# A change to a kernel

A Trainium2 kernel in raw Bass. Each change is traced through the code before it is run; then its result is given, and at the end why.

## The inputs

From the reference program:

~~~python
kernel_name = 'mk_rec_standalone_d1_rec_r8_160dc5'
~~~

The reference program's inputs, by name, type and shape:

~~~text
r_items: int32 [512, 50]
r_inputs: int32 [512, 50]
r_alias_inputs: int32 [512, 50]
L0_rec_item_features: float32 [12501, 128]
L0_rec_adj_row: int32 [150000]
L0_rec_adj_col: int32 [150000]
L0_rec_adj_val: float32 [150000]
L0_rec_emb: float32 [12501, 128]
L0_rec_w_1: float32 [256, 128]
L0_rec_w_2: float32 [128, 1]
L0_rec_glu1_w: float32 [128, 128]
L0_rec_glu1_b: float32 [128]
L0_rec_glu2_w: float32 [128, 128]
~~~

## The kernel

This version passes the check below. Parts that the changes do not touch are left out, as marked.

~~~python
from contextlib import ExitStack
import concourse.bass as bass
from concourse import mybir
ALU = mybir.AluOpType
ACT = mybir.ActivationFunctionType
AX_X = mybir.AxisListType.X
F32 = mybir.dt.float32
BF16 = mybir.dt.bfloat16
I32 = mybir.dt.int32
P = 128
W_K = 12.0
EPS = 1e-12
LAYERS = 2
def ge(eng, sem, value):
    if isinstance(value, int) and value <= 0:
        return
    eng.wait_ge(sem, value)
def recommender_program(nc, items, inputs, alias, features, adj_row, adj_col, adj_val, emb,
                        w_1, w_2, glu1_w, glu1_b, glu2_w, out):
    B, L = items.shape
    N, D = emb.shape
    E = adj_row.shape[0]
    BT = B // P
    BUCKET = 256
    NB = -(-N // BUCKET)
    ROWS = NB * BUCKET
    COLS = E // P
    TAIL = E - COLS * P
    C = 8
    SG = 8
    GR = -(-(COLS + 1) // (C * SG))
    R = 4
    NK = -(-(SG * C * P + NB * (R - 1)) // (R * P))
    LC = NK * R
    ECOLS = (GR * SG + 2) * C
    T = 24
    NT = -(-((E + GR * NB * (R - 1) + NB * (P - 1)) // P) // T) * T
    NST = NT // T
    Q = 4
    FAR = float(2 ** 20)
    SR, PR = 8, 4
    assert NST % 2 == 0 and SG % Q == 0 and D == P and 0 < TAIL < P and T % SR == 0 and SR % PR == 0
    LOOP = 2 * min(NST // 2 - 1, L // 2, NB // 2)
    LG = 4
    NG = -(-L // LG)
    PART = -(-NB // NG)
    NS = -(-N // 512)
    REM = N - (NS - 1) * 512
    TW = -(-NT // 3)
    with ExitStack() as ctx:
        def sb(name, shape, dt=F32):
            return ctx.enter_context(nc.sbuf_tensor(name, shape, dt))
        def sem(name):
            return ctx.enter_context(nc.semaphore(name))
        slots = nc.dram_tensor("sorted_edges", [NT * P // R, 2 * R], F32).ap()
        table1 = nc.dram_tensor("table1", [ROWS, D], F32).ap()
        combined = nc.dram_tensor("combined", [ROWS, D], F32).ap()
        acc = sb("acc", [P, ROWS])
# ... lines 59 to 61 left out
        def carve(base, words, dt=F32):
            v = base[:, at[0]:at[0] + words]
            at[0] += words
            return v if dt == F32 else v.bitcast(dt)
# ... lines 66 to 99 left out
        nh1 = carve(big, L * P)
        xT = carve(big, 2 * LG * P).rearrange("p (s n) -> p s n", s=2)
        ysum = carve(big, 2 * LG * P).rearrange("p (s n) -> p s n", s=2)
        nh2 = carve(big, 2 * LG * P).rearrange("p (s n) -> p s n", s=2)
        hsum = carve(big, 4 * D).rearrange("p (s d) -> p s d", s=4)
        hrow = carve(big, D)
        hsT = carve(big, P)
        bias2 = carve(big, P)
        beta = carve(big, L)
        sess = carve(big, 4 * D).rearrange("p (s d) -> p s d", s=4)
        selT = carve(big, P)
        junk = carve(big, D)
        rown = carve(big, 8)
        assert at[0] <= ROWS
        seq = ring[:, :].rearrange("p (h l d) -> p h l d", h=2, l=L)
        stage = sb("stage", [P, 4 * 512 * 2])
        ostage = stage[:, :].rearrange("p (s n) -> p s n", s=4)
        gnr = sb("gnr", [P, 2, 2, D])
        ident = sb("ident", [P, P])
# ... lines 119 to 127 left out
        sqj = sb("sqj", [P, 2, D])
        tot = sb("tot", [P, NB])
        ginv2 = sb("ginv2", [P, 2 * NB])
# ... lines 131 to 171 left out
        ssq = sb("ssq", [P, 2 * NB])
        ginv = sb("ginv", [P, 2 * NB])
        w1a = sb("w1a", [D, D])
        w1b = sb("w1b", [D, D])
# ... lines 176 to 178 left out
        g1T = sb("g1T", [D, D])
        g2T = sb("g2T", [D, D])
        b1c = sb("b1c", [D, 1])
# ... lines 182 to 184 left out
        bank = [ctx.enter_context(nc.psum_tensor(f"bank{i}", [P, 512], F32)) for i in range(8)]
        def octv(b):
            return bank[b][:, 0:NB * C].rearrange("p (b t) -> p b t", t=C)
# ... lines 188 to 194 left out
        s_v = sem("s_v")
# ... lines 196 to 239 left out
        s_ssq = sem("s_ssq")
# ... lines 241 to 246 left out
        s_nrm = sem("s_nrm")
        s_gi = sem("s_gi")
# ... lines 249 to 252 left out
        s_sq = s_g[0:2 * NG]
        s_x = sem("s_x")
        s_xc = sem("s_xc")
        s_hs = sem("s_hs")
        s_hT = sem("s_hT")
        s_z = sem("s_z")
        s_th = sem("s_th")
        s_hsc = sem("s_hsc")
        s_p2 = sem("s_p2")
        s_b2 = sem("s_b2")
        s_y = sem("s_y")
        s_ya = sem("s_ya")
        s_sg = sem("s_sg")
        s_bt = sem("s_bt")
        s_bm = sem("s_bm")
        s_ss = sem("s_ss")
        s_sn = sem("s_sn")
        s_sT = sem("s_sT")
        s_sTc = sem("s_sTc")
        s_sc = sem("s_sc")
        s_sca = sem("s_sca")
        s_scv = sem("s_scv")
        s_out = [sem(f"s_out{i}") for i in range(4)]
        block = ctx.enter_context(nc.Block())
        GRP = 7
# ... lines 278 to 285 left out
        def _(sp):
            sp.wait_ge(s_init, 3)
            for n, (dst, src) in enumerate(((e_row, adj_row), (e_col, adj_col), (e_val, adj_val))):
                sp.dma_start(dst[:, 0:COLS], src[0:COLS * P].rearrange("(p t) -> p t", t=COLS)).then_inc(s_edge, 16)
                sp.dma_start(dst[0:TAIL, COLS:COLS + 1],
                             src[COLS * P:E].rearrange("(p t) -> p t", t=1)).then_inc(s_edge, 16)
            sp.wait_ge(s_cst, 1)
            sp.dma_start(slots.rearrange("(p x) w -> p (x w)", p=P), acc[:, 0:NT * 2]).then_inc(s_zero, 16)
            sp.wait_ge(s_free, GR + 2)
            lines = slots.rearrange("(j x) w -> j (x w)", x=P // R)
            full = NT // P
            sp.dma_start(big[:, 0:full * 2 * P].rearrange("p (m w) -> p m w", m=full),
                         lines[0:full * P, :].rearrange("(m p) w -> p m w", p=P)).then_inc(s_meta, 16)
            sp.dma_start(big[0:NT - full * P, full * 2 * P:(full + 1) * 2 * P], lines[full * P:NT, :]
                         ).then_inc(s_meta, 16)
            for r in range(NB // GRP):
                sp.wait_ge(s_t1a, (GRP * (r + 1) + 1) // 2)
                sp.wait_ge(s_t1v, (GRP * (r + 1)) // 2)
                a, b = 2 * GRP * r, 2 * GRP * (r + 1)
                sp.dma_start(tab[0][:, a:b, :], big_rows[:, a:b, :]).then_inc(s_t1w, 16)
            sp.wait_ge(s_t1w, 16 * (NB // GRP))
            sp.dma_start(big_rows[:, 0:emb_full, :],
                         emb[0:emb_full * P, :].rearrange("(g p) d -> p g d", p=P)).then_inc(s_eld, 16)
            sp.wait_ge(s_fz, 1)
            sp.dma_start(big_rows[0:emb_rest, emb_full, :], emb[emb_full * P:N, :]).then_inc(s_eld, 16)
            sp.wait_ge(s_ec, NB)
            sp.dma_start(big_rows[0:emb_rest, emb_full, :], features[emb_full * P:N, :]).then_inc(s_fld, 16)
            sp.dma_start(big_rows[:, 0:emb_full, :],
                         features[0:emb_full * P, :].rearrange("(g p) d -> p g d", p=P)).then_inc(s_fld, 16)
            for r in range(NB // GRP):
                sp.wait_ge(s_cmb, GRP * (r + 1))
                a, b = 2 * GRP * r, 2 * GRP * (r + 1)
                sp.dma_start(tab[1][:, a:b, :], ring_rows[:, a:b, :]).then_inc(s_cw, 16)
            for bt in range(BT):
                for q in range(-(-NS // 2)):
                    m = (-(-NS // 2)) * bt + q
                    sp.wait_ge(s_sca, m + 1)
                    if 2 * q + 1 < NS:
                        sp.wait_ge(s_scv, (NS // 2) * bt + q + 1)
                    a, b = 1024 * q, min(1024 * q + 1024, N)
                    sp.dma_start(out[bt * P:(bt + 1) * P, a:b], ostage[:, m % 4, 0:b - a]).then_inc(s_out[m % 4], 16)
            total = (-(-NS // 2)) * BT
            for i in range(4):
                sp.wait_ge(s_out[i], 16 * ((total - i + 3) // 4))
# ... lines 330 to 357 left out
            def opened(n, waits):
                pool.wait_ge(s_gate, n + 1)
                for s, v in waits:
                    ge(pool, s, v)
                pool.tensor_tensor(gate[:, 0:1], gate[:, 1:2], gate[:, 1:2], ALU.add).then_inc(s_gate, 1)
# ... lines 363 to 373 left out
            def gather_step(layer, source, c, h):
                opened(GR + NST * layer + c, [(s_mr, NST * layer + c + 1)] +
                       ([(s_mm, NT * layer + T * (c - 1))] if not (isinstance(c, int) and c < 2) else []))
                for u in range(T):
                    s = h * T + u
                    pool.indirect_dma_start(msg[:, s, :], None, source,
                                            bass.IndirectOffsetOnAxis(cring[:, s:s + 1], 0)).then_inc(s_g[s], 16)
# ... lines 381 to 399 left out
        def _(act):
# ... lines 401 to 410 left out
            act.copy(g1T[:, :], bank[5][:, 0:D]).then_inc(s_wTc, 1)
            act.copy(g2T[:, :], bank[5][:, D:2 * D]).then_inc(s_wTc, 1)
            act.copy(eT[:, :], bank[5][:, 2 * D:2 * D + L]).then_inc(s_wTc, 1)
            act.wait_ge(s_pos, 1)
            act.copy(posb[:, :], bank[6][:, 0:L]).then_inc(s_posc, 1)
            def evacuate():
                act.copy(moved[:, :, :].rearrange("p c w -> p w c"),
                         bank[4][:, 0:2 * LC].rearrange("p (w c) -> p w c", w=2)).then_inc(s_gev, 1)
# ... lines 419 to 437 left out
            for m in range(-(-NT // P)):
                w = min(P, NT - P * m)
                act.wait_ge(s_mtr, m + 1)
                act.copy(m_val[:, m * P:m * P + w], bank[2 + m % 2][:, 0:w]).then_inc(s_mta, 1)
            for g in range(0, NB, 2):
                act.wait_ge(s_t1, g + 1)
                act.copy(big[:, 2 * D * g:2 * D * (g + 1)], bank[5][:, 0:2 * D]).then_inc(s_t1a, 1)
            act.wait_ge(s_eld, 32)
            def emb_rows(c, h):
                act.wait_ge(s_eT, c + 1)
                act.copy(idle[:, h:h + 1], ones[:, 0:1])
                act.copy(gnr[:, h, :, :], big_rows[:, bass.ds(2 * c, 2), :]).then_inc(s_ec, 1)
            with act.Fori(0, LOOP // 2) as i:
                for h in range(2):
# ... lines 452 to 454 left out
            for g in range(NB):
                act.wait_ge(s_t2, g + 1)
                act.copy(acc[:, 2 * D * g:2 * D * (g + 1)], bank[5 + g % 2][:, 0:2 * D]).then_inc(s_g2r, 1)
            act.wait_ge(s_g2r, NB)
            for g in range(NB):
                for q in range(2):
                    ge(act, s_ssq, 2 * g + q - 1)
                    act.activation(sqj[:, q, :], acc[:, (2 * g + q) * D:(2 * g + q + 1) * D], ACT.Square,
                                   scale=1.0 / (LAYERS + 1), accum_out=ssq[:, 2 * g + q:2 * g + q + 1]).then_inc(s_ssq, 1)
            act.wait_ge(s_ssq, 2 * NB)
            act.activation(ginv[:, :], ssq[:, :], ACT.Sqrt).then_inc(s_nrm, 1)
            def normalise(k):
                if k == 0:
                    act.wait_ge(s_gi, 3)
                for g in range(PART * k, min(NB, PART * (k + 1))):
                    ge(act, s_gnT, g - 1)
                    for q in range(2):
                        last = act.activation(gnr[:, g % 2, q, :], acc[:, (2 * g + q) * D:(2 * g + q + 1) * D], ACT.Copy,
                                              scale=ginv2[:, 2 * g + q:2 * g + q + 1])
                    last.then_inc(s_gn, 1)
            def tanh_step(bt, k):
                m, w = NG * bt + k, min(LG, L - LG * k)
                act.wait_ge(s_z, m + 1)
                ge(act, s_y, NG * (bt - 1) + k + 1)
                for j in range(w):
                    l = LG * k + j
                    last = act.activation(nh1[:, l * P:(l + 1) * P], bank[2 + m % 2][:, j * P:(j + 1) * P],
                                          ACT.Tanh, bias=posb[:, L - 1 - l:L - l])
                last.then_inc(s_th, 1)
            def read_in(bt, k):
                if bt == BT:
                    return
                m, w = NG * bt + k, min(LG, L - LG * k)
                if k < NG:
                    act.wait_ge(s_x, m + 1)
                    ge(act, s_z, m - 1)
                    act.copy(xT[:, m % 2, 0:w * P], bank[m % 2][:, 0:w * P]).then_inc(s_xc, 1)
                if k:
                    tanh_step(bt, k - 1)
            for k in range(NG + 1):
                read_in(0, k)
                normalise(k)
            for bt in range(BT):
                act.wait_ge(s_hT, bt + 1)
                act.copy(hsT[:, :], bank[4][:, P:2 * P]).then_inc(s_hsc, 1)
                for k in range(NG):
                    m, w = NG * bt + k, min(LG, L - LG * k)
                    act.wait_ge(s_ya, m + 1)
                    ge(act, s_bt, m - 1)
                    act.activation(nh2[:, m % 2, 0:w * P], ysum[:, m % 2, 0:w * P], ACT.Sigmoid).then_inc(s_sg, 1)
                    if k % 4 == 3:
                        read_in(bt + 1, k // 4)
                act.wait_ge(s_sn, 5 * bt + 1)
                act.activation(rown[:, 1:2], rown[:, 0:1], ACT.Sqrt).then_inc(s_sn, 1)
                for n in range(NS):
                    if n % 2:
                        if NG // 4 + n // 2 <= NG:
                            read_in(bt + 1, NG // 4 + n // 2)
                        continue
                    m = (-(-NS // 2)) * bt + n // 2
                    w = 512 if n < NS - 1 else REM
                    act.wait_ge(s_sc, NS * bt + n + 1)
                    ge(act, s_out[m % 4], 16 * (m // 4))
                    act.copy(ostage[:, m % 4, 0:w], bank[5][:, 0:w]).then_inc(s_sca, 1)
        @block.vector
        def _(dve):
# ... lines 521 to 528 left out
            def link(ins):
                chain[0] += 1
                ins.then_inc(s_v, 1)
                dve.wait_ge(s_v, chain[0])
            dve.wait_ge(s_edge, 96)
            dve.wait_ge(s_init, 5)
# ... lines 535 to 538 left out
            with dve.Fori(0, GR) as g:
# ... lines 540 to 544 left out
                dve.wait_ge(s_h, SG * (g + 1) + Q)
                dve.tensor_copy(gcnt[:, bass.ds(g, 1), :], bank[4][:, 0:NB].unsqueeze(1)).then_inc(s_red, 1)
            dve.wait_ge(s_red, GR + 1)
            link(dve.tensor_scalar(gpad_i[:, :, :], gcnt[:, :, :], float(R - 1), None, ALU.add))
# ... lines 549 to 585 left out
            def build(n, h):
                dve.tensor_tensor(oh[:, h, :, :], iota_bc[:, :, :],
                                  bkt[:, bass.ds(n * C, C)].unsqueeze(1).broadcast_to([P, NB, C]),
                                  ALU.is_equal).then_inc(s_oh, 1)
            def hot_columns(n, r):
                dve.wait_ge(s_val, C * n + 1)
                dve.tensor_tensor(hot_c[:, r, :, :], iota_c[:, :, :],
                                  place_c[:, r % 2, :].unsqueeze(1).broadcast_to([P, LC, C]), ALU.is_equal).then_inc(s_hc, 1)
            def hot_partitions(n, r, part):
                t = slice(part * C // 2, (part + 1) * C // 2)
                if part == 0:
                    dve.wait_ge(s_pm, n + 1)
                dve.tensor_tensor(at_p[:, r, t, :], iota_p[:, :].unsqueeze(1).broadcast_to([P, C // 2, P]),
                                  place_p[:, r % 2, t].unsqueeze(2).broadcast_to([P, C // 2, P]),
                                  ALU.is_equal).then_inc(s_hp, 1)
# ... lines 601 to 626 left out
            def targets(g, part):
                if part == 0:
                    dve.tensor_copy(dsnow[:, :], dscol[:, bass.ds(g, 1)])
                    dve.tensor_scalar(begun[0:NB + 1, :], block_at[0:NB + 1, :], lscol[:, bass.ds(g, 1)], None,
                                      ALU.is_ge).then_inc(s_bg, 1)
                else:
                    dve.wait_ge(s_dst, g + 1)
                    dve.wait_ge(s_free, g + 2)
                    dve.tensor_tensor(block_to[:, :], bank[7][:, 0:NK], block_id[:, :], ALU.add).then_inc(s_to, 1)
# ... lines 636 to 664 left out
            def fetch(c, h, layer):
                dve.tensor_copy(mlo[:, h * T:(h + 1) * T], m_lo[:, bass.ds(c * T, T)])
                dve.tensor_copy(mval[:, h * T:(h + 1) * T], m_val[:, bass.ds(c * T, T)])
                dve.tensor_copy(cring[:, h * T:(h + 1) * T], m_col[:, bass.ds(c * T, T)]).then_inc(s_mr, 1)
            def one_hot(u):
                dve.tensor_scalar(onehot[:, u % SR, :], iota_r[:, :], mlo[:, u:u + 1], mval[:, u:u + 1],
                                  ALU.is_equal, ALU.mult).then_inc(s_S, 1)
            def session_inputs():
                dve.wait_ge(s_sess, 48)
                dve.tensor_copy(al_f[:, :, :], al_i[:, :, :])
                link(dve.tensor_copy(it_f[:, :, :], it_i[:, :, :]))
                link(dve.tensor_scalar(it_n[:, :, :], it_f[:, :, :], 0.0, float(N), ALU.is_lt, ALU.mult))
                link(dve.tensor_tensor(it_f[:, :, :], it_f[:, :, :], it_n[:, :, :], ALU.add))
                link(dve.tensor_scalar(it_n[:, :, :], it_f[:, :, :], 0.0, float(N - 1), ALU.max, ALU.min))
                link(dve.tensor_scalar(mask[:, :, :], in_i[:, :, :], 0.0, None, ALU.not_equal))
                link(dve.tensor_reduce(mcnt[:, :], mask[:, :, :], AX_X, ALU.add))
                link(dve.reciprocal(mrec[:, :], mcnt[:, :]))
                for bt in range(BT):
                    link(dve.tensor_scalar(maskn[:, bt, :], mask[:, bt, :], mrec[:, bt:bt + 1], None, ALU.mult))
            def session_rows(l, v):
                dve.wait_ge(s_v, v + l)
                for bt in range(BT):
                    last = dve.scalar_tensor_tensor(junkl[:, bt, :], iota_l[:, :], al_f[:, bt, bass.ds(l, 1)],
                                                    it_n[:, bt, :], ALU.is_equal, ALU.mult,
                                                    accum_out=sidf[:, bass.ds(l, 1), bt])
                last.then_inc(s_v, 1)
            def add_embeddings(c, h):
                dve.wait_ge(s_eT, c + 3)
                dve.wait_ge(s_acc, NT + T * (c + 1) + 1)
                dve.tensor_tensor(acc[:, bass.ds(2 * D * c, 2 * D)], acc[:, bass.ds(2 * D * c, 2 * D)],
                                  bank[5 + h][:, 0:2 * D], ALU.add).then_inc(s_ea, 1)
            def round_step(layer, c, h, last=False):
                if not last:
                    fetch(c + 1, 1 - h, layer)
                for u in range(T):
                    j = NT * layer + T * c + u
                    dve.wait_ge(s_mm, j + 1)
                    if not last or u + SR < T:
                        if u + SR == T:
                            dve.wait_ge(s_mr, NST * layer + c + 2)
                        one_hot((h * T + u + SR) % (2 * T))
                    off = dve.value_load(tile_off[0:1, bass.ds(T * c + u, 1)], min_val=0, max_val=ROWS - BUCKET)
                    dve.wait_ge(s_acc, j + 1)
                    if layer and u == 0:
                        dve.wait_ge(s_ea, c + 2 if not isinstance(c, int) else min(c, NB) + 2)
                    dve.tensor_tensor(acc[:, bass.ds(off, BUCKET)], acc[:, bass.ds(off, BUCKET)],
                                      bank[u % PR][:, 0:BUCKET], ALU.add).then_inc(s_acc, 1)
                if layer == 0 and not (isinstance(c, int) and c >= L):
                    session_rows(c, v1)
# ... lines 714 to 717 left out
            for layer in range(LAYERS):
                if layer:
                    dve.wait_ge(s_mm, NT)
                fetch(0, 0, layer)
                dve.wait_ge(s_mr, NST * layer + 1)
                for u in range(SR):
                    one_hot(u)
# ... lines 725 to 734 left out
                if layer == 0:
                    chain[0] += L
                    dve.wait_ge(s_v, chain[0])
                    dve.tensor_copy(sidi[:, :, :], sidf[:, :, :]).then_inc(s_sid, 1)
                    for g in range(1, NB, 2):
# ... lines 740 to 743 left out
            dve.wait_ge(s_fld, 32)
            dve.wait_ge(s_mm, LAYERS * NT)
            for g in range(NB):
                cols = slice(2 * D * g, 2 * D * (g + 1))
                dve.wait_ge(s_g2r, g + 1)
                dve.scalar_tensor_tensor(ring[:, cols], acc[:, cols], 1.0 / (LAYERS + 1), big[:, cols],
                                         ALU.mult, ALU.add).then_inc(s_cmb, 1)
            dve.wait_ge(s_nrm, 1)
            dve.tensor_scalar(ginv[:, :], ginv[:, :], EPS, None, ALU.max).then_inc(s_gi, 1)
            dve.wait_ge(s_gi, 1)
            dve.reciprocal(ginv[:, :], ginv[:, :]).then_inc(s_gi, 1)
            dve.wait_ge(s_gi, 2)
            dve.tensor_scalar(ginv2[:, :], ginv[:, :], 1.0 / (LAYERS + 1), None, ALU.mult).then_inc(s_gi, 1)
            def operand(k):
                for g in range(PART * k, min(NB, PART * (k + 1))):
                    dve.wait_ge(s_gnT, g + 1)
                    dve.tensor_copy(acc[:, 2 * D * g:2 * D * (g + 1)], bank[5 + g % 2][:, 0:2 * D]).then_inc(s_gnc, 1)
            dve.wait_ge(s_cw, 16 * (NB // GRP))
            def read_in(bt, k):
                if bt == BT or k == NG:
                    return
                dve.wait_ge(s_sq[bt % 2 * NG + k], 16 * (NST + min(LG, L - LG * k) * (bt // 2 + 1)))
                dve.wait_ge(s_v, chain[0])
                for l in range(LG * k, min(L, LG * k + LG)):
                    if l >= 2:
                        dve.wait_ge(s_v, h_at[l - 2])
                        last = dve.scalar_tensor_tensor(hsum[:, l % 4, :], seq[:, bt % 2, l, :],
                                                        maskn[:, bt, l:l + 1], hsum[:, (l - 2) % 4, :],
                                                        ALU.mult, ALU.add)
                    else:
                        last = dve.tensor_scalar(hsum[:, l, :], seq[:, bt % 2, l, :], maskn[:, bt, l:l + 1],
                                                 None, ALU.mult)
                    last.then_inc(s_v, 1)
                    chain[0] += 1
                    h_at[l] = chain[0]
                if k == NG - 1:
                    dve.wait_ge(s_v, chain[0])
                    if bt:
                        dve.wait_ge(s_hT, bt)
                    dve.tensor_tensor(hrow[:, :], hsum[:, (L - 1) % 4, :], hsum[:, (L - 2) % 4, :],
                                      ALU.add).then_inc(s_hs, 1)
            def weigh(bt, k):
                m, w = NG * bt + k, min(LG, L - LG * k)
                dve.wait_ge(s_bt, m + 1)
                dve.tensor_tensor(beta[:, LG * k:LG * k + w], bank[(4, 7)[m % 2]][:, 0:w],
                                  mask[:, bt, LG * k:LG * k + w], ALU.mult).then_inc(s_bm, 1)
                dve.wait_ge(s_bm, m + 1)
                for l in range(LG * k, LG * k + w):
                    if l >= 2:
                        dve.wait_ge(s_v, e_at[l - 2])
                        last = dve.scalar_tensor_tensor(sess[:, l % 4, :], seq[:, bt % 2, l, :], beta[:, l:l + 1],
                                                        sess[:, (l - 2) % 4, :], ALU.mult, ALU.add)
                    else:
                        last = dve.tensor_scalar(sess[:, l, :], seq[:, bt % 2, l, :], beta[:, l:l + 1], None, ALU.mult)
                    last.then_inc(s_v, 1)
                    chain[0] += 1
                    e_at[l] = chain[0]
            h_at, e_at = {}, {}
            for k in range(NG):
                read_in(0, k)
                operand(k)
            for bt in range(BT):
                dve.wait_ge(s_p2, bt + 1)
                dve.tensor_scalar(bias2[:, :], bank[7][:, P:2 * P], b1c[:, 0:1], None, ALU.add).then_inc(s_b2, 1)
                dve.wait_ge(s_b2, bt + 1)
                for k in range(NG):
                    m, w = NG * bt + k, min(LG, L - LG * k)
                    dve.wait_ge(s_y, m + 1)
                    ge(dve, s_sg, m - 1)
                    dve.tensor_tensor(ysum[:, m % 2, 0:w * P].rearrange("p (l n) -> p l n", n=P),
                                      bank[5 + m % 2][:, 0:w * P].rearrange("p (l n) -> p l n", n=P),
                                      bias2[:, :].unsqueeze(1).broadcast_to([P, w, P]), ALU.add).then_inc(s_ya, 1)
                    if k:
                        weigh(bt, k - 1)
                    if k % 4 == 3:
                        read_in(bt + 1, k // 4)
                weigh(bt, NG - 1)
                dve.wait_ge(s_v, chain[0])
                dve.tensor_tensor(junk[:, :], sess[:, (L - 1) % 4, :], sess[:, (L - 2) % 4, :], ALU.add).then_inc(s_ss, 1)
                dve.wait_ge(s_ss, bt + 1)
                dve.tensor_tensor_reduce(sess[:, 0, :], junk[:, :], junk[:, :], 1.0, 0.0, ALU.mult, ALU.add,
                                         rown[:, 0:1]).then_inc(s_sn, 1)
                dve.wait_ge(s_sn, 5 * bt + 2)
                dve.tensor_scalar(rown[:, 2:3], rown[:, 1:2], EPS, None, ALU.max).then_inc(s_sn, 1)
                dve.wait_ge(s_sn, 5 * bt + 3)
                dve.reciprocal(rown[:, 3:4], rown[:, 2:3]).then_inc(s_sn, 1)
                dve.wait_ge(s_sn, 5 * bt + 4)
                dve.tensor_scalar(sess[:, 1, :], junk[:, :], rown[:, 3:4], W_K, ALU.mult, ALU.mult).then_inc(s_sn, 1)
                dve.wait_ge(s_sT, bt + 1)
                dve.tensor_copy(selT[:, :], bank[4][:, 2 * P:3 * P]).then_inc(s_sTc, 1)
                for n in range(1, NS, 2):
                    m = (-(-NS // 2)) * bt + n // 2
                    dve.wait_ge(s_sc, NS * bt + n + 1)
                    ge(dve, s_out[m % 4], 16 * (m // 4))
                    dve.tensor_copy(ostage[:, m % 4, 512:1024], bank[6][:, :]).then_inc(s_scv, 1)
                    if NG // 4 + n // 2 <= NG:
                        read_in(bt + 1, NG // 4 + n // 2)
        @block.tensor
        def _(pe):
            pe.wait_ge(s_wts, 112)
            pe.wait_ge(s_cst, 14)
            pe.transpose(bank[5][:, 0:D], g1[:, :], ident[:, :]).then_inc(s_wT, 1)
            pe.transpose(bank[5][:, D:2 * D], g2[:, :], ident[:, :]).then_inc(s_wT, 1)
            pe.transpose(bank[5][:, 2 * D:2 * D + L], erow[:, :], ident[0:L, 0:L]).then_inc(s_wT, 1)
            pe.wait_ge(s_wTc, 3)
            pe.matmul(bank[6][:, 0:L], w1a[:, :], eT[:, :], start=True, stop=True).then_inc(s_pos, 1)
            pe.wait_ge(s_posc, 1)
            pe.sem_inc(s_h, Q)
# ... lines 852 to 885 left out
            def permute(n, s):
                r = (s - 2) % Q
                for t in range(C):
                    if t % (C // 2) == 0:
                        pe.wait_ge(s_hp, 2 * n + t // (C // 2) + 1)
                    pe.wait_ge(s_val, C * (n + 2) + t + 2)
                    last = pe.matmul(bank[4][:, 0:2 * LC], at_p[:, r, t, :],
                                     at_c[:, r, t, :, :].rearrange("p w c -> p (w c)"),
                                     start=(s == 2 and t == 0), stop=(s == 1 and t == C - 1),
                                     skip_group_check=True)
                last.then_inc(s_pm, 1)
# ... lines 897 to 925 left out
            def transpose_embeddings(c, h):
                pe.wait_ge(s_ec, c + 1)
                pe.wait_ge(s_ea, c + 1)
                for q in range(2):
                    last = pe.transpose(bank[5 + h][:, q * D:(q + 1) * D], gnr[:, h, q, :], ident[:, :])
                last.then_inc(s_eT, 1)
            def products(layer, c, it, h):
                for u in range(T):
                    j = NT * layer + T * c + u
                    pe.wait_ge(s_g[h * T + u], 16 * ((NST // 2) * layer + it + 1))
                    pe.wait_ge(s_S, j + 1)
                    ge(pe, s_acc, j + 2 - PR)
                    pe.matmul(bank[u % PR][:, 0:BUCKET], msg[:, h * T + u, :], onehot[:, u % SR, :],
                              start=True, stop=True).then_inc(s_mm, 1)
            for layer in range(LAYERS):
                if layer == 1:
# ... lines 942 to 958 left out
                for g in range(NB):
# ... lines 960 to 966 left out
                    last.then_inc((s_t1, s_t2)[layer], 1)
            def operand(k):
                for g in range(PART * k, min(NB, PART * (k + 1))):
                    pe.wait_ge(s_gn, g + 1)
                    if g < 2:
                        pe.wait_ge(s_g2r, NB)
                    ge(pe, s_gnc, g - 1)
                    for q in range(2):
                        last = pe.transpose(bank[5 + g % 2][:, q * D:(q + 1) * D], gnr[:, g % 2, q, :], ident[:, :])
                    last.then_inc(s_gnT, 1)
            def first_product(bt, k):
                m, w = NG * bt + k, min(LG, L - LG * k)
                pe.wait_ge(s_xc, m + 1)
                ge(pe, s_th, m - 1)
                pe.matmul(bank[2 + m % 2][:, 0:w * P], w1b[:, :], xT[:, m % 2, 0:w * P],
                          start=True, stop=True).then_inc(s_z, 1)
            def read_in(bt, k):
                if bt == BT:
                    return
                m, w = NG * bt + k, min(LG, L - LG * k)
                if k < NG:
                    pe.wait_ge(s_sq[bt % 2 * NG + k], 16 * (NST + w * (bt // 2 + 1)))
                    ge(pe, s_xc, m - 1)
                    for j in range(w):
                        last = pe.transpose(bank[m % 2][:, j * P:(j + 1) * P], seq[:, bt % 2, LG * k + j, :],
                                            ident[:, :])
                    last.then_inc(s_x, 1)
                if k:
                    first_product(bt, k - 1)
            def read_out(bt, k):
                m, w = NG * bt + k, min(LG, L - LG * k)
                pe.wait_ge(s_sg, m + 1)
                ge(pe, s_bm, m - 1)
                for j in range(w):
                    last = pe.matmul(bank[(4, 7)[m % 2]][:, j:j + 1], nh2[:, m % 2, j * P:(j + 1) * P], w2c[:, :],
                                     start=True, stop=True)
                last.then_inc(s_bt, 1)
            for k in range(NG + 1):
                read_in(0, k)
                operand(k)
            for bt in range(BT):
                pe.wait_ge(s_hs, bt + 1)
                if bt:
                    pe.wait_ge(s_sTc, bt)
                pe.transpose(bank[4][:, P:2 * P], hrow[:, :], ident[:, :]).then_inc(s_hT, 1)
                pe.wait_ge(s_hsc, bt + 1)
                pe.matmul(bank[7][:, P:2 * P], g2T[:, :], hsT[:, :], start=True, stop=True).then_inc(s_p2, 1)
                for k in range(NG):
                    m, w = NG * bt + k, min(LG, L - LG * k)
                    pe.wait_ge(s_th, m + 1)
                    if k < 2:
                        pe.wait_ge(s_gnc, NB)
                        ge(pe, s_sca, (-(-NS // 2)) * bt)
                        ge(pe, s_scv, (NS // 2) * bt)
                    else:
                        pe.wait_ge(s_ya, m - 1)
                    pe.matmul(bank[5 + m % 2][:, 0:w * P], g1T[:, :], nh1[:, k * LG * P:(k * LG + w) * P],
                              start=True, stop=True).then_inc(s_y, 1)
                    if k:
                        if k == 1:
                            pe.wait_ge(s_b2, bt + 1)
                        read_out(bt, k - 1)
                    if k % 4 == 3:
                        read_in(bt + 1, k // 4)
                read_out(bt, NG - 1)
                pe.wait_ge(s_bm, NG * (bt + 1))
                pe.wait_ge(s_sn, 5 * (bt + 1))
                pe.transpose(bank[4][:, 2 * P:3 * P], sess[:, 1, :], ident[:, :]).then_inc(s_sT, 1)
                pe.wait_ge(s_sTc, bt + 1)
                for n in range(NS):
                    w = 512 if n < NS - 1 else REM
                    if n < 2:
                        pe.wait_ge(s_ya, NG * (bt + 1))
                    elif n % 2:
                        pe.wait_ge(s_scv, (NS // 2) * bt + n // 2)
                    else:
                        pe.wait_ge(s_sca, (-(-NS // 2)) * bt + n // 2)
                    pe.matmul(bank[5 + n % 2][:, 0:w], selT[:, :], acc[:, 512 * n:512 * n + w],
                              start=True, stop=True).then_inc(s_sc, 1)
                    if n % 2 and NG // 4 + n // 2 <= NG:
                        read_in(bt + 1, NG // 4 + n // 2)
_INS = ["r_items", "r_inputs", "r_alias_inputs", "L0_rec_item_features", "L0_rec_adj_row", "L0_rec_adj_col",
        "L0_rec_adj_val", "L0_rec_emb", "L0_rec_w_1", "L0_rec_w_2", "L0_rec_glu1_w", "L0_rec_glu1_b", "L0_rec_glu2_w"]
def kernel(**inputs):
    import numpy as _np
    import concourse.bacc as _bacc
    from concourse import mybir as _mybir
    from concourse.bass_utils import run_bass_kernel_spmd as _run
    nc = _bacc.Bacc("TRN2", target_bir_lowering=False, num_devices=1)
    arrays, args = {}, []
    for name in _INS:
        a = _np.ascontiguousarray(inputs[name])
        arrays[f"in_{name}"] = a
        args.append(nc.dram_tensor(f"in_{name}", a.shape, _mybir.dt.from_np(a.dtype), kind="ExternalInput").ap())
    shape = (inputs["r_items"].shape[0], inputs["L0_rec_emb"].shape[0])
    args.append(nc.dram_tensor("scores", shape, _mybir.dt.float32, kind="ExternalOutput").ap())
    recommender_program(nc, *args)
    r = _run(nc, [arrays], core_ids=[0])
    return r.results[0]["scores"]
~~~

## The check

Each version is built for the chip and then run in the instruction-level simulator with its race detector on. The run must end, and the outputs must be finite and agree with the reference within bounds. A version can fail by a data race, a semaphore race, a deadlock, NaN or inf, wrong values, a read of memory that it has not written, or a refusal by the build. The simulator fills memory that was never written with NaN and refuses most reads of bytes that still belong to an earlier tile. The race detector takes semaphore waits and drains, with what follows from them, as order. Queue order serves between TensorE's matmuls and transposes, except in the row-tile case below; on another engine it does not order a compute instruction's write after an earlier compute instruction's read, whatever the distance. It also counts as data races, when nothing orders them, two engines on one PSUM bank and 32-partition quadrant, reads included; two matmuls from different row tiles of one tiling mode into one bank and quadrant; and two Pool instructions in which different Q7 cores both read or both write the same 16 partitions, the cores being counted from each operand's start partition. A wait on an engine's compute instruction covers its earlier compute instructions. Most reads of SBUF or PSUM bytes last written under another tensor's name are refused, padding included.

## Change 1, to the kernel above

~~~diff
--- before.py
+++ after.py
@@ -46,6 +46,7 @@
     PART = -(-NB // NG)
     NS = -(-N // 512)
     REM = N - (NS - 1) * 512
+    assert PART * NG >= NB and 2 * NG >= NS
     TW = -(-NT // 3)
     with ExitStack() as ctx:
         def sb(name, shape, dt=F32):
@@ -456,13 +457,13 @@
                 act.wait_ge(s_t2, g + 1)
                 act.copy(acc[:, 2 * D * g:2 * D * (g + 1)], bank[5 + g % 2][:, 0:2 * D]).then_inc(s_g2r, 1)
             act.wait_ge(s_g2r, NB)
-            for g in range(NB):
-                for q in range(2):
-                    ge(act, s_ssq, 2 * g + q - 1)
-                    act.activation(sqj[:, q, :], acc[:, (2 * g + q) * D:(2 * g + q + 1) * D], ACT.Square,
-                                   scale=1.0 / (LAYERS + 1), accum_out=ssq[:, 2 * g + q:2 * g + q + 1]).then_inc(s_ssq, 1)
-            act.wait_ge(s_ssq, 2 * NB)
-            act.activation(ginv[:, :], ssq[:, :], ACT.Sqrt).then_inc(s_nrm, 1)
+            def squares(k):
+                for g in range(PART * k, min(NB, PART * (k + 1))):
+                    for q in range(2):
+                        ge(act, s_ssq, 2 * g + q - 1)
+                        act.activation(sqj[:, q, :], acc[:, (2 * g + q) * D:(2 * g + q + 1) * D], ACT.Square,
+                                       scale=1.0 / (LAYERS + 1), accum_out=ssq[:, 2 * g + q:2 * g + q + 1]
+                                       ).then_inc(s_ssq, 1)
             def normalise(k):
                 if k == 0:
                     act.wait_ge(s_gi, 3)
@@ -478,44 +479,44 @@
                 ge(act, s_y, NG * (bt - 1) + k + 1)
                 for j in range(w):
                     l = LG * k + j
-                    last = act.activation(nh1[:, l * P:(l + 1) * P], bank[2 + m % 2][:, j * P:(j + 1) * P],
+                    last = act.activation(nh1[:, l * P:(l + 1) * P], bank[1][:, j * P:(j + 1) * P],
                                           ACT.Tanh, bias=posb[:, L - 1 - l:L - l])
                 last.then_inc(s_th, 1)
             def read_in(bt, k):
-                if bt == BT:
+                if bt >= BT:
                     return
                 m, w = NG * bt + k, min(LG, L - LG * k)
                 if k < NG:
                     act.wait_ge(s_x, m + 1)
                     ge(act, s_z, m - 1)
-                    act.copy(xT[:, m % 2, 0:w * P], bank[m % 2][:, 0:w * P]).then_inc(s_xc, 1)
+                    act.copy(xT[:, m % 2, 0:w * P], bank[0][:, 0:w * P]).then_inc(s_xc, 1)
                 if k:
                     tanh_step(bt, k - 1)
             for k in range(NG + 1):
                 read_in(0, k)
-                normalise(k)
-            for bt in range(BT):
-                act.wait_ge(s_hT, bt + 1)
-                act.copy(hsT[:, :], bank[4][:, P:2 * P]).then_inc(s_hsc, 1)
+                squares(k)
+            act.wait_ge(s_ssq, 2 * NB)
+            act.activation(ginv[:, :], ssq[:, :], ACT.Sqrt).then_inc(s_nrm, 1)
+            for w in range(BT + 1):
                 for k in range(NG):
-                    m, w = NG * bt + k, min(LG, L - LG * k)
-                    act.wait_ge(s_ya, m + 1)
-                    ge(act, s_bt, m - 1)
-                    act.activation(nh2[:, m % 2, 0:w * P], ysum[:, m % 2, 0:w * P], ACT.Sigmoid).then_inc(s_sg, 1)
-                    if k % 4 == 3:
-                        read_in(bt + 1, k // 4)
-                act.wait_ge(s_sn, 5 * bt + 1)
-                act.activation(rown[:, 1:2], rown[:, 0:1], ACT.Sqrt).then_inc(s_sn, 1)
-                for n in range(NS):
-                    if n % 2:
-                        if NG // 4 + n // 2 <= NG:
-                            read_in(bt + 1, NG // 4 + n // 2)
-                        continue
-                    m = (-(-NS // 2)) * bt + n // 2
-                    w = 512 if n < NS - 1 else REM
-                    act.wait_ge(s_sc, NS * bt + n + 1)
-                    ge(act, s_out[m % 4], 16 * (m // 4))
-                    act.copy(ostage[:, m % 4, 0:w], bank[5][:, 0:w]).then_inc(s_sca, 1)
+                    if w < BT:
+                        m, n = NG * w + k, min(LG, L - LG * k) * P
+                        act.wait_ge(s_ya, m + 1)
+                        ge(act, s_bt, m - 1)
+                        act.activation(nh2[:, m % 2, 0:n], ysum[:, m % 2, 0:n], ACT.Sigmoid).then_inc(s_sg, 1)
+                    read_in(w + 1, k)
+                    if w == 0:
+                        normalise(k)
+                    elif 2 * k < NS:
+                        m = (-(-NS // 2)) * (w - 1) + k
+                        n = 512 if 2 * k < NS - 1 else REM
+                        act.wait_ge(s_sc, NS * (w - 1) + 2 * k + 1)
+                        ge(act, s_out[m % 4], 16 * (m // 4))
+                        act.copy(ostage[:, m % 4, 0:n], bank[5][:, 0:n]).then_inc(s_sca, 1)
+                read_in(w + 1, NG)
+                if w < BT:
+                    act.wait_ge(s_sn, 5 * w + 1)
+                    act.activation(rown[:, 1:2], rown[:, 0:1], ACT.Sqrt).then_inc(s_sn, 1)
         @block.vector
         def _(dve):
             dve.memset(e_row[:, COLS:ECOLS], -1).then_inc(s_init, 1)
@@ -748,19 +749,13 @@
                 dve.wait_ge(s_g2r, g + 1)
                 dve.scalar_tensor_tensor(ring[:, cols], acc[:, cols], 1.0 / (LAYERS + 1), big[:, cols],
                                          ALU.mult, ALU.add).then_inc(s_cmb, 1)
-            dve.wait_ge(s_nrm, 1)
-            dve.tensor_scalar(ginv[:, :], ginv[:, :], EPS, None, ALU.max).then_inc(s_gi, 1)
-            dve.wait_ge(s_gi, 1)
-            dve.reciprocal(ginv[:, :], ginv[:, :]).then_inc(s_gi, 1)
-            dve.wait_ge(s_gi, 2)
-            dve.tensor_scalar(ginv2[:, :], ginv[:, :], 1.0 / (LAYERS + 1), None, ALU.mult).then_inc(s_gi, 1)
             def operand(k):
                 for g in range(PART * k, min(NB, PART * (k + 1))):
                     dve.wait_ge(s_gnT, g + 1)
                     dve.tensor_copy(acc[:, 2 * D * g:2 * D * (g + 1)], bank[5 + g % 2][:, 0:2 * D]).then_inc(s_gnc, 1)
             dve.wait_ge(s_cw, 16 * (NB // GRP))
             def read_in(bt, k):
-                if bt == BT or k == NG:
+                if bt >= BT or k == NG:
                     return
                 dve.wait_ge(s_sq[bt % 2 * NG + k], 16 * (NST + min(LG, L - LG * k) * (bt // 2 + 1)))
                 dve.wait_ge(s_v, chain[0])
@@ -801,43 +796,53 @@
             h_at, e_at = {}, {}
             for k in range(NG):
                 read_in(0, k)
-                operand(k)
-            for bt in range(BT):
-                dve.wait_ge(s_p2, bt + 1)
-                dve.tensor_scalar(bias2[:, :], bank[7][:, P:2 * P], b1c[:, 0:1], None, ALU.add).then_inc(s_b2, 1)
-                dve.wait_ge(s_b2, bt + 1)
+            dve.wait_ge(s_nrm, 1)
+            dve.tensor_scalar(ginv[:, :], ginv[:, :], EPS, None, ALU.max).then_inc(s_gi, 1)
+            dve.wait_ge(s_gi, 1)
+            dve.reciprocal(ginv[:, :], ginv[:, :]).then_inc(s_gi, 1)
+            dve.wait_ge(s_gi, 2)
+            dve.tensor_scalar(ginv2[:, :], ginv[:, :], 1.0 / (LAYERS + 1), None, ALU.mult).then_inc(s_gi, 1)
+            for w in range(BT + 1):
+                if w < BT:
+                    dve.wait_ge(s_hT, w + 1)
+                    dve.tensor_copy(hsT[:, :], bank[4][:, P:2 * P]).then_inc(s_hsc, 1)
+                    dve.wait_ge(s_p2, w + 1)
+                    dve.tensor_scalar(bias2[:, :], bank[7][:, P:2 * P], b1c[:, 0:1], None, ALU.add).then_inc(s_b2, 1)
+                    dve.wait_ge(s_b2, w + 1)
                 for k in range(NG):
-                    m, w = NG * bt + k, min(LG, L - LG * k)
-                    dve.wait_ge(s_y, m + 1)
-                    ge(dve, s_sg, m - 1)
-                    dve.tensor_tensor(ysum[:, m % 2, 0:w * P].rearrange("p (l n) -> p l n", n=P),
-                                      bank[5 + m % 2][:, 0:w * P].rearrange("p (l n) -> p l n", n=P),
-                                      bias2[:, :].unsqueeze(1).broadcast_to([P, w, P]), ALU.add).then_inc(s_ya, 1)
-                    if k:
-                        weigh(bt, k - 1)
-                    if k % 4 == 3:
-                        read_in(bt + 1, k // 4)
-                weigh(bt, NG - 1)
-                dve.wait_ge(s_v, chain[0])
-                dve.tensor_tensor(junk[:, :], sess[:, (L - 1) % 4, :], sess[:, (L - 2) % 4, :], ALU.add).then_inc(s_ss, 1)
-                dve.wait_ge(s_ss, bt + 1)
-                dve.tensor_tensor_reduce(sess[:, 0, :], junk[:, :], junk[:, :], 1.0, 0.0, ALU.mult, ALU.add,
-                                         rown[:, 0:1]).then_inc(s_sn, 1)
-                dve.wait_ge(s_sn, 5 * bt + 2)
-                dve.tensor_scalar(rown[:, 2:3], rown[:, 1:2], EPS, None, ALU.max).then_inc(s_sn, 1)
-                dve.wait_ge(s_sn, 5 * bt + 3)
-                dve.reciprocal(rown[:, 3:4], rown[:, 2:3]).then_inc(s_sn, 1)
-                dve.wait_ge(s_sn, 5 * bt + 4)
-                dve.tensor_scalar(sess[:, 1, :], junk[:, :], rown[:, 3:4], W_K, ALU.mult, ALU.mult).then_inc(s_sn, 1)
-                dve.wait_ge(s_sT, bt + 1)
-                dve.tensor_copy(selT[:, :], bank[4][:, 2 * P:3 * P]).then_inc(s_sTc, 1)
-                for n in range(1, NS, 2):
-                    m = (-(-NS // 2)) * bt + n // 2
-                    dve.wait_ge(s_sc, NS * bt + n + 1)
-                    ge(dve, s_out[m % 4], 16 * (m // 4))
-                    dve.tensor_copy(ostage[:, m % 4, 512:1024], bank[6][:, :]).then_inc(s_scv, 1)
-                    if NG // 4 + n // 2 <= NG:
-                        read_in(bt + 1, NG // 4 + n // 2)
+                    if w < BT:
+                        m, n = NG * w + k, min(LG, L - LG * k)
+                        dve.wait_ge(s_y, m + 1)
+                        ge(dve, s_sg, m - 1)
+                        dve.tensor_tensor(ysum[:, m % 2, 0:n * P].rearrange("p (l n) -> p l n", n=P),
+                                          bank[2 + m % 2][:, 0:n * P].rearrange("p (l n) -> p l n", n=P),
+                                          bias2[:, :].unsqueeze(1).broadcast_to([P, n, P]), ALU.add).then_inc(s_ya, 1)
+                    if w and k == 0:
+                        dve.wait_ge(s_sT, w)
+                        dve.tensor_copy(selT[:, :], bank[4][:, 2 * P:3 * P]).then_inc(s_sTc, 1)
+                    if w < BT and k:
+                        weigh(w, k - 1)
+                    read_in(w + 1, k)
+                    if w == 0:
+                        operand(k)
+                    elif 2 * k + 1 < NS:
+                        m = (-(-NS // 2)) * (w - 1) + k
+                        dve.wait_ge(s_sc, NS * (w - 1) + 2 * k + 2)
+                        ge(dve, s_out[m % 4], 16 * (m // 4))
+                        dve.tensor_copy(ostage[:, m % 4, 512:1024], bank[6][:, :]).then_inc(s_scv, 1)
+                if w < BT:
+                    weigh(w, NG - 1)
+                    dve.wait_ge(s_v, chain[0])
+                    dve.tensor_tensor(junk[:, :], sess[:, (L - 1) % 4, :], sess[:, (L - 2) % 4, :], ALU.add).then_inc(s_ss, 1)
+                    dve.wait_ge(s_ss, w + 1)
+                    dve.tensor_tensor_reduce(sess[:, 0, :], junk[:, :], junk[:, :], 1.0, 0.0, ALU.mult, ALU.add,
+                                             rown[:, 0:1]).then_inc(s_sn, 1)
+                    dve.wait_ge(s_sn, 5 * w + 2)
+                    dve.tensor_scalar(rown[:, 2:3], rown[:, 1:2], EPS, None, ALU.max).then_inc(s_sn, 1)
+                    dve.wait_ge(s_sn, 5 * w + 3)
+                    dve.reciprocal(rown[:, 3:4], rown[:, 2:3]).then_inc(s_sn, 1)
+                    dve.wait_ge(s_sn, 5 * w + 4)
+                    dve.tensor_scalar(sess[:, 1, :], junk[:, :], rown[:, 3:4], W_K, ALU.mult, ALU.mult).then_inc(s_sn, 1)
         @block.tensor
         def _(pe):
             pe.wait_ge(s_wts, 112)
@@ -977,22 +982,17 @@
             def first_product(bt, k):
                 m, w = NG * bt + k, min(LG, L - LG * k)
                 pe.wait_ge(s_xc, m + 1)
-                ge(pe, s_th, m - 1)
-                pe.matmul(bank[2 + m % 2][:, 0:w * P], w1b[:, :], xT[:, m % 2, 0:w * P],
-                          start=True, stop=True).then_inc(s_z, 1)
-            def read_in(bt, k):
-                if bt == BT:
+                ge(pe, s_th, m)
+                pe.matmul(bank[1][:, 0:w * P], w1b[:, :], xT[:, m % 2, 0:w * P], start=True, stop=True).then_inc(s_z, 1)
+            def rows_in(bt, k):
+                if bt >= BT:
                     return
                 m, w = NG * bt + k, min(LG, L - LG * k)
-                if k < NG:
-                    pe.wait_ge(s_sq[bt % 2 * NG + k], 16 * (NST + w * (bt // 2 + 1)))
-                    ge(pe, s_xc, m - 1)
-                    for j in range(w):
-                        last = pe.transpose(bank[m % 2][:, j * P:(j + 1) * P], seq[:, bt % 2, LG * k + j, :],
-                                            ident[:, :])
-                    last.then_inc(s_x, 1)
-                if k:
-                    first_product(bt, k - 1)
+                pe.wait_ge(s_sq[bt % 2 * NG + k], 16 * (NST + w * (bt // 2 + 1)))
+                ge(pe, s_xc, m)
+                for j in range(w):
+                    last = pe.transpose(bank[0][:, j * P:(j + 1) * P], seq[:, bt % 2, LG * k + j, :], ident[:, :])
+                last.then_inc(s_x, 1)
             def read_out(bt, k):
                 m, w = NG * bt + k, min(LG, L - LG * k)
                 pe.wait_ge(s_sg, m + 1)
@@ -1001,50 +1001,52 @@
                     last = pe.matmul(bank[(4, 7)[m % 2]][:, j:j + 1], nh2[:, m % 2, j * P:(j + 1) * P], w2c[:, :],
                                      start=True, stop=True)
                 last.then_inc(s_bt, 1)
-            for k in range(NG + 1):
-                read_in(0, k)
-                operand(k)
-            for bt in range(BT):
-                pe.wait_ge(s_hs, bt + 1)
-                if bt:
-                    pe.wait_ge(s_sTc, bt)
-                pe.transpose(bank[4][:, P:2 * P], hrow[:, :], ident[:, :]).then_inc(s_hT, 1)
-                pe.wait_ge(s_hsc, bt + 1)
-                pe.matmul(bank[7][:, P:2 * P], g2T[:, :], hsT[:, :], start=True, stop=True).then_inc(s_p2, 1)
+            def scores(bt, n):
+                if bt < 0 or n >= NS:
+                    return
+                w = 512 if n < NS - 1 else REM
+                if n % 2:
+                    ge(pe, s_scv, (NS // 2) * bt + n // 2)
+                else:
+                    ge(pe, s_sca, (-(-NS // 2)) * bt + n // 2)
+                pe.matmul(bank[5 + n % 2][:, 0:w], selT[:, :], acc[:, 512 * n:512 * n + w],
+                          start=True, stop=True).then_inc(s_sc, 1)
+            for k in range(NG):
+                rows_in(0, k)
+                if k:
+                    first_product(0, k - 1)
+            first_product(0, NG - 1)
+            for w in range(BT + 1):
+                if w < BT:
+                    pe.wait_ge(s_hs, w + 1)
+                    pe.transpose(bank[4][:, P:2 * P], hrow[:, :], ident[:, :]).then_inc(s_hT, 1)
+                    pe.wait_ge(s_hsc, w + 1)
+                    pe.matmul(bank[7][:, P:2 * P], g2T[:, :], hsT[:, :], start=True, stop=True).then_inc(s_p2, 1)
                 for k in range(NG):
-                    m, w = NG * bt + k, min(LG, L - LG * k)
-                    pe.wait_ge(s_th, m + 1)
-                    if k < 2:
+                    if w < BT:
+                        m, n = NG * w + k, min(LG, L - LG * k) * P
+                        if k:
+                            read_out(w, k - 1)
+                        pe.wait_ge(s_th, m + 1)
+                        ge(pe, s_ya, m - 1)
+                        pe.matmul(bank[2 + m % 2][:, 0:n], g1T[:, :], nh1[:, k * LG * P:k * LG * P + n],
+                                  start=True, stop=True).then_inc(s_y, 1)
+                    rows_in(w + 1, k)
+                    if w == 0:
+                        operand(k)
+                    elif k == 0:
+                        pe.wait_ge(s_sn, 5 * w)
+                        pe.transpose(bank[4][:, 2 * P:3 * P], sess[:, 1, :], ident[:, :]).then_inc(s_sT, 1)
+                        pe.wait_ge(s_sTc, w)
                         pe.wait_ge(s_gnc, NB)
-                        ge(pe, s_sca, (-(-NS // 2)) * bt)
-                        ge(pe, s_scv, (NS // 2) * bt)
-                    else:
-                        pe.wait_ge(s_ya, m - 1)
-                    pe.matmul(bank[5 + m % 2][:, 0:w * P], g1T[:, :], nh1[:, k * LG * P:(k * LG + w) * P],
-                              start=True, stop=True).then_inc(s_y, 1)
-                    if k:
-                        if k == 1:
-                            pe.wait_ge(s_b2, bt + 1)
-                        read_out(bt, k - 1)
-                    if k % 4 == 3:
-                        read_in(bt + 1, k // 4)
-                read_out(bt, NG - 1)
-                pe.wait_ge(s_bm, NG * (bt + 1))
-                pe.wait_ge(s_sn, 5 * (bt + 1))
-                pe.transpose(bank[4][:, 2 * P:3 * P], sess[:, 1, :], ident[:, :]).then_inc(s_sT, 1)
-                pe.wait_ge(s_sTc, bt + 1)
-                for n in range(NS):
-                    w = 512 if n < NS - 1 else REM
-                    if n < 2:
-                        pe.wait_ge(s_ya, NG * (bt + 1))
-                    elif n % 2:
-                        pe.wait_ge(s_scv, (NS // 2) * bt + n // 2)
-                    else:
-                        pe.wait_ge(s_sca, (-(-NS // 2)) * bt + n // 2)
-                    pe.matmul(bank[5 + n % 2][:, 0:w], selT[:, :], acc[:, 512 * n:512 * n + w],
-                              start=True, stop=True).then_inc(s_sc, 1)
-                    if n % 2 and NG // 4 + n // 2 <= NG:
-                        read_in(bt + 1, NG // 4 + n // 2)
+                    scores(w - 1, 2 * k)
+                    if k and w + 1 < BT:
+                        first_product(w + 1, k - 1)
+                    scores(w - 1, 2 * k + 1)
+                if w + 1 < BT:
+                    first_product(w + 1, NG - 1)
+                if w < BT:
+                    read_out(w, NG - 1)
 _INS = ["r_items", "r_inputs", "r_alias_inputs", "L0_rec_item_features", "L0_rec_adj_row", "L0_rec_adj_col",
         "L0_rec_adj_val", "L0_rec_emb", "L0_rec_w_1", "L0_rec_w_2", "L0_rec_glu1_w", "L0_rec_glu1_b", "L0_rec_glu2_w"]
 def kernel(**inputs):
~~~

### Trace

1. The hunks in order.
- Setup: one new assert over `PART`, `NG`, `NS`.
- ACT: `squares(k)` (acc, `sqj`, `ssq`, `s_ssq`) replaces the whole-table loop. The Sqrt into `ginv` moves after it.
- ACT: tanh reads `bank[1]`, the xT copy reads `bank[0]`, and the `hsT` copy leaves ACT. The main loop becomes `for w in range(BT + 1)`, with sigmoid for w, read-in for w+1 and score evacuation for w-1.
- DVE: the `ginv` chain moves after `read_in(0, k)`. DVE now copies `hsT` from `bank[4]`. ysum reads `bank[2 + m % 2]`, the selT copy sits at k == 0 of the next w, and bank 6 evacuation is skewed by one.
- PE: `rows_in` uses bank 0, `first_product` bank 1, y banks 2/3, `scores` banks 5/6. The waits on `s_b2` and on `s_bm` at `NG * (bt + 1)` are gone.

2. Sizes. `seq` views all of `ring` as h=2, l=L, d, and its rows are transposed against `ident`, so d = 128 and ring holds 256·L words. `ring[:, cols]` runs to 256·NB, so L >= NB. `NB // GRP` store rounds of 7 must cover NB, so NB is a multiple of 7. The visible carve of `big` is 128L + 3·1024 + 512 + 128·3 + L + 512 + 256 + 8 = 129L + 4744 <= 256·NB. NB = 35 gives L <= 32 < 35, so it is excluded. NB = 42 allows L of 42 to 46, and NB = 49 allows 49 to 60. NB = 56 would put acc, big and ring at 168 KiB, with 16 KiB of stage on top, which leaves about 24 KiB of the usable space for everything else. The likely case is NB = 49, L = 50: NG = 13, NS = 25, PART = 4. The assert holds: 52 >= 49 and 26 >= 25.

3. Bank 0 and bank 1, now single-buffered. `rows_in` has `ge(pe, s_xc, m)`: at m = 1 the copy of m = 0 is done. `first_product` has `ge(pe, s_th, m)` in the same way. At m = 0, are old accumulation reads of banks 0/1 by DVE finished? PE waits `s_sq`, whose gathers take rows whose stores raise `s_cw`; those stores wait for `s_cmb`, which DVE raises after its accumulations. The Pool lines are left out. The transition rests on those waits, which precede the change.

4. xT and nh1. ACT's `ge(act, s_z, m - 1)` guards slot m % 2 against the product of m-2. `tanh_step` waits `s_y` at NG·(bt-1)+k+1 before overwriting a chunk of nh1: for bt = 1, k = 0 this is 1, the y of w = 0, k = 0. Closed.

5. Banks 2/3 for y: `ge(pe, s_ya, m - 1)`, so at m = 2 one ysum is done, the reader of the same bank. Closed. Banks 5/6: at w = 0 `operand` uses them with `s_gnc`. The first score waits `s_gnc, NB`; later ones wait sca = 13·bt + n//2 for even n and scv = 12·bt + n//2 for odd n. At bt = 1, n = 0, sca 13 covers every bank 5 copy of bt = 0. Closed.

6. hsT on DVE. The write follows `s_hT` at w+1. PE issued the previous p2 before that transpose, and the Trainium skill's TensorE page says matmuls start and complete in program order, so the old hsT read is finished. bias2 is rewritten after `s_p2`; the previous ysum reads lead through `s_ya`, `s_sg`, `s_bt` to DVE's wait in `weigh(w-1, 12)`. Closed.

7. The removed `s_b2` wait. Can `read_out(w, 0)` write bank 7 (m = 13 at w = 1) while DVE reads p2 there? It waits `s_sg` m+1, which follows `s_ya` m+1, issued by DVE after waiting `s_b2`. Closed. The p2 write to bank 7 waits `s_hsc`, which DVE raises after the last `weigh` of w-1. Closed.

8. selT and sess. PE's sT transpose waits `s_sn, 5 * w`, past all weighs of w-1. DVE's `weigh(w, 0)`, which writes sess, comes at k = 1, after DVE waited `s_sT` at k = 0. `read_out(w, 0)` on bank 4 or 7 follows PE's wait `s_sTc`. Closed.

9. The removed `pe.wait_ge(s_bm, NG * (bt + 1))`. What now stands between DVE's last beta read and PE's next write of bank 4? PE ends w = 0 with `first_product(1, 12)` and `read_out(0, 12)`, m = 12, so `(4, 7)[0]` is bank 4, columns 0:2, raising `s_bt` to 13. It then starts w = 1: `pe.wait_ge(s_hs, 2)` and `pe.transpose(bank[4][:, P:2 * P], hrow...)`.

10. When is `s_hs` 2 raised? In DVE's `read_in(1, 12)`, called inside w = 0 at k = 12: `weigh(0, 11)` came just before it. `weigh(0, 12)` comes after the k loop: `dve.wait_ge(s_bt, 13)`, then the read of `bank[4][:, 0:2]` into beta, then `s_bm`. Thus `s_hs` can stand at 2 before the read is issued.

11. Does another wait before that transpose cover `weigh(0, 12)`? `read_out(0, 12)` has `ge(pe, s_bm, 11)`, which covers m = 10 only. `first_product` waits on `s_xc` and `s_th`, both ACT counts, and ACT has so far waited on DVE for `s_ya` 13 and `s_gi`, all raised earlier than this weigh. `s_hsc` comes after the transpose. Nothing orders the pair. The transpose directly follows the read_out whose completion releases DVE's read, so PE writes bank 4 while DVE may read it, over the same partitions. Disjoint columns do not help: the Trainium skill's PSUM page says a different address in the same bank and quadrant still collides.

12. Parity. For NG even, m = NG·w - 1 is odd, the last beta is in bank 7, and p2 is guarded by `s_hsc`; the pair would be ordered. Step 2 gives NG = 13 for L of 49 to 52, and 11 for L of 42 to 44 at NB = 42. Even NG needs L of 45, 46 or 53 to 56. BT must be at least 2; `bt % 2` and `bt // 2` in the gather counts suggest more than that. So the odd case is by far the likelier.

13. Deadlock, briefly. PE at w = 1 waits `s_sn` 5, needing ACT's Sqrt at the end of w = 0, after `read_in(1, 13)`, whose `s_z` is issued before `read_out(0, 12)`. At k, ACT's tanh k-1 needs `first_product(w+1, k-1)`, issued after score 2k, which needs only the copy of k-1. DVE's `weigh(w, k-1)` needs read_out at the head of PE's k. No cycle. Score counts: ACT waits 25(w-1)+2k+1 and DVE 25(w-1)+2k+2, matching the issue order.

14. `squares` and `normalise`. `squares` covers 4·13 = 52 >= 49 groups; Sqrt waits 98. `normalise(0)` waits `s_gi` 3, which DVE raises before its w loop. `acc` is overwritten by `operand` only after `s_gnT`, so after normalise has read it. Closed.

15. Weighing: counts and values come out right, and the buffers other than bank 4 are guarded. The unordered pair at the boundary between sessions, the beta read of the last odd-count chunk against the hrow transpose, arises on every schedule when NG is odd. The forecast is a race report on bank 4. The doubt left is the parity of NG.

Verdict before the run: it fails with a data race (chance of passing: 14 in 100).

### Result

The version deadlocked.

~~~text
DeadlockException: Deadlock detected!
simulate(): machine quiescent with 9 timeline(s) still parked — deadlock:
  Core 0: PE waits for ACT, ACT waits for PE.
  The program has branches, so an instruction said to be still to come may never run.
  Core 0: PE is stuck at I-15191 (EventSemaphore, just before kernel.py:980): s_gn (Sem208) is 4 and must be >= 5. ACT I-3137 (Activation, kernel.py:473) would add 1, but comes 6 instructions after I-3130, where ACT is stuck; 44 more instructions would add to it.
  Core 0: ACT is stuck at I-3130 (EventSemaphore, just before kernel.py:482): s_z (Sem216) is 13 and must be >= 14. PE I-15208 (Matmult, kernel.py:986) would add 1, but comes 13 instructions after I-15191, where PE is stuck; 38 more instructions would add to it.
  Core 0: DVE is stuck at I-10796 (TensorCopy, kernel.py:755): s_gnT (Sem209) is 4 and must be >= 5. PE I-15193 (Matmult, kernel.py:980) would add 1, but comes 2 instructions after I-15191, where PE is stuck; 44 more instructions would add to it.
  Core 0: SP is stuck at I-107 (EventSemaphore, just before kernel.py:327): s_sca (Sem231) is 0 and must be >= 1. ACT I-3415 (TensorCopy, kernel.py:515) would add 1, but comes 204 instructions after I-3130, where ACT is stuck; 51 more instructions would add to it.
  Core 0: PL is stuck at I-1314 (RegisterMove, just before kernel.py:397): s_ss (Sem226) is 0 and mus
~~~

## Trying a fix

ACT stands at `s_z` 13, needing 14: with NG = 13, that is `tanh_step(1, 0)` inside `read_in(1, 1)` at w = 0, k = 1. The missing `first_product(1, 0)` comes on PE after `operand(1)`, where PE needs `s_gn` 5. The fifth increment is in ACT's `normalise(1)`, which the change placed after `read_in(w + 1, k)`: a circle that step 13 missed. DVE's `s_gnT` 5 follows from it; the last message line is cut. Normalisation must precede the tanh wait; moving it on ACT leaves PE's order intact. NG = 13 also makes step 11's bank 4 overlap real: the hrow transpose needs `weigh(w - 1, 12)` finished. The removed `s_bm` wait returns there, before the first conflicting write.

~~~diff
--- before.py
+++ after.py
@@ -505,8 +505,8 @@
                         ge(act, s_bt, m - 1)
                         act.activation(nh2[:, m % 2, 0:n], ysum[:, m % 2, 0:n], ACT.Sigmoid).then_inc(s_sg, 1)
-                    read_in(w + 1, k)
                     if w == 0:
                         normalise(k)
-                    elif 2 * k < NS:
+                    read_in(w + 1, k)
+                    if w and 2 * k < NS:
                         m = (-(-NS // 2)) * (w - 1) + k
                         n = 512 if 2 * k < NS - 1 else REM
@@ -1020,4 +1020,5 @@
                 if w < BT:
                     pe.wait_ge(s_hs, w + 1)
+                    ge(pe, s_bm, NG * w)
                     pe.transpose(bank[4][:, P:2 * P], hrow[:, :], ident[:, :]).then_inc(s_hT, 1)
                     pe.wait_ge(s_hsc, w + 1)
~~~

`normalise(k)` then needs only PE's `operand(k)` and DVE's copies; PE's preceding `rows_in(1, k)` needs the xT copy of k - 1, already issued. The product for tanh k - 1 follows `operand(k)`, so the circle opens. The `s_bm` wait needs 13·w, released by the `read_out` before it, and cannot block. No count or buffer changes. The remaining doubt is a race that the deadlock hid, likely around Pool's left-out gather waits. Chance of passing: 83 in 100.

The patched version passed the check.

The run confirms that the circle is open and that no second fault shows; nothing ran on a chip. Moving `normalise(k)` cures it, at the price of queuing ACT's w = 0 read-in behind normalisation. The "must" of the try is too strong: by the printed lines, putting `operand(k)` after `first_product` on PE would also do. The try's "only" leaves out the `s_gi` 3 that `normalise(0)` waits for, which DVE raises before its w loop. The `s_bm` hunk, untested alone, gives up PE's chance to start the hrow transpose before the last beta read; at w = 2 that read is on bank 7, where `s_hsc` already served.

## Why change 1 failed

The rule comes from the code: each engine meets its waits in program order, so engines deadlock when each waits ahead of the increment that another of them is waiting for. Serving a pair of handoffs in the same order on both engines is one way to avoid this, and the passing kernel did so: PE's `read_in(0, k)`, holding `first_product`, ran before `operand(k)`, as ACT's `read_in(0, k)` ran before `normalise(k)`. A chip would hang too: the Trainium skill's page on debugging hangs lists unsatisfiable semaphore waits as a cause.

The trace in hindsight. Step 13 went wrong. It says `first_product(w+1, k-1)` is "issued after score 2k, which needs only the copy of k-1", and concludes "No cycle". That holds for w >= 1; at w = 0 scores are empty and `operand(k)` stands in that place, waiting on `s_gn`. Step 14 followed the `s_gi` wait of `normalise(0)`, but not the tanh wait that change 1 put ahead of the later `s_gn` increments. Writing PE's and ACT's lists side by side for w = 0, k = 1 would have shown the reversed order.

Step 15 therefore ranked the wrong fault first. The bank 4 race of steps 9 to 12 was not reached, as PE stops earlier, and no run tested it alone. Its reasoning stands: NG is odd, and 13 + 1 + 38 = 52 first products give BT = 4. The last beta of session w - 1 has m = 13w - 1, so bank 4 is at stake at w = 1 and w = 3. The patched version orders that pair by `ge(pe, s_bm, NG * w)`. Step 7 holds: the patched version passed without the `s_b2` wait on PE. Step 2's guess of NB = 49 agrees with `s_gn`: 4 + 1 + 44.

To carry over. When a software pipeline is skewed across engines, list each engine's waits and increments in program order for every kind of trip, including the first, where a different helper fills the slot, and check that no circle of two or more engines forms in which each waits ahead of the increment that another needs. Opposite orders of two handoffs are a fault only where they close such a circle.
